# A change to a kernel

A Trainium2 kernel in raw Bass. Each change is traced through the code before it is run; then its result is given, and at the end why.

## The inputs

From the reference program:

~~~python
kernel_name = 'mk_adaln_d1_jaxref_r4_cf4cc1'
~~~

The reference program's inputs, by name, type and shape:

~~~text
L0_attn_x: float32 [4, 2048, 256]
L0_attn_Wq: float32 [256, 256]
L0_attn_Wk: float32 [256, 256]
L0_attn_Wv: float32 [256, 256]
L0_attn_Wo: float32 [256, 256]
L0_ffn_norm_gamma: float32 [256]
L0_ffn_slot_norm_gamma: float32 [256]
L0_ffn_slot_embeds: float32 [8, 128, 256]
L0_ffn_w1: float32 [8, 256, 1024]
L0_ffn_b1: float32 [8, 1024]
L0_ffn_w2: float32 [8, 1024, 256]
L0_ffn_b2: float32 [8, 256]
L0_c: float32 [4, 256]
L0_wmod: float32 [256, 1536]
~~~

## The kernel

This version passes the check below. Parts that the changes do not touch are left out, as marked.

~~~python
import concourse.bass as bass
from concourse import mybir
from contextlib import ExitStack
import numpy as np
B, T, D = 4, 2048, 256
H, HD = 16, 16
P = 128
NT = T // P
NC = 4
CH = T // NC
KD = D // P
E, S, HID = 8, 128, 1024
M = E * S
JH = HID // P
# ... lines 15 to 66 left out
FIRST_MAX = [next(m for m, x in enumerate(MAXES) if x[0] == k) for k in range(NK)]
# ... lines 68 to 83 left out
def after_units(last, behind):
    out = {}
    for i, u in enumerate(last):
# ... lines 87 to 90 left out
EVAC_AFTER = after_units(LAST_UNIT_OF_CHUNK, EVAC_BEHIND)
TURN_AFTER = after_units(LAST_UNIT_OF_CHUNK, TURN_BEHIND)
GATHER_AFTER = after_units(LAST_UNIT_OF_CHUNK, GATHER_BEHIND)
ESLOTS = 4
QU = 2 * NC
RSETS = 5
SETS_OF_BATCH = [5, 3, 3, 3]
def set_of(b, i):
    return i % SETS_OF_BATCH[b]
def set_parked(b, i):
    before = [(d, j) for d in range(b + 1) for j in range(QU) if d < b or j <= i]
    return 32 * sum(set_of(d, j) == set_of(b, i) for d, j in before)
def adaln_block(nc, x, Wq, Wk, Wv, Wo, norm_gamma, slot_gamma, slot_embeds, w1, b1, w2, b2, cond, wmod,
# ... lines 104 to 106 left out
    x1_park = nc.dram_tensor("x1_park", (B, P, NT * D), f32, kind="Internal").ap()
    q_park = nc.dram_tensor("q_parts", (PROWS, H, T), bf16, kind="Internal").ap()
    k_park = nc.dram_tensor("k_parts", (PROWS + PARTS, H, T), bf16, kind="Internal").ap()
    mod_park = nc.dram_tensor("modulation", (B, 4 * D), f32, kind="Internal").ap()
    nc.disable_value_cache = True
    ctx = ExitStack()
    with ctx:
        def sb(name, shape, dt=f32):
            return ctx.enter_context(nc.sbuf_tensor(name, shape, dt))
        def sem(name):
            return ctx.enter_context(nc.semaphore(name))
        snT = sb("snT", [P, KD, M])
        wqkT = sb("wqkT", [P, KD, 4, P])
        wvT = sb("wvT", [P, KD, D])
# ... lines 121 to 135 stand in the diff
        mv = sb("mv", [P, NT, 2])
        rstd = sb("rstd", [P, NT])
        ssq = sb("ssq", [P, NT])
        rnorm = sb("rnorm", [P, NT])
# ... lines 140 to 153 left out
        R1 = sb("R1", [P, 16384])
# ... lines 155 to 157 left out
        def view(r, a, n, dt=f32):
            v = r[:, a:a + n]
            return v if dt == f32 else v.bitcast(dt)
        kst = [view(R1, 8192 * i, 4096, bf16).rearrange("p (h t) -> p h t", h=HG) for i in range(2)]
        qst = [view(R1, 8192 * i + 4096, 4096, bf16).rearrange("p (h t) -> p h t", h=HG) for i in range(2)]
        Eb = [view(R2, 2048 * i, 2048).rearrange("p (h t) -> p h t", h=HG) for i in range(ESLOTS)]
        vall = view(R2, 8192, NT * H * VC).rearrange("p (t h c) -> p t h c", t=NT, h=H)
        outT = [view(R2, 12800 + 512 * i, 512) for i in range(2)]
        otok = view(R4, 0, 4096).rearrange("p (t d) -> p t d", d=D)
        xres = view(R1, 4096, 4096).rearrange("p (t d) -> p t d", d=D)
        xh = view(R4, 0, 4096).rearrange("p (t d) -> p t d", d=D)
        hT = view(R1, 8192, 4096).rearrange("p (k t) -> p k t", k=KD)
        rope = [view(R4, 0, 2048), view(R4, 2048, 2048), view(R3, 0, 2048), view(R2, 14336, 2048), view(R2, 4096, 2048)]
        rope_prod = [v.rearrange("p (n t) -> p n t", t=CH) for v in rope]
        rope_out = [v[:, 0:1024] for v in rope]
        rope_part = [[v[:, 1024 + 512 * j:1536 + 512 * j].bitcast(bf16) for j in range(2)] for v in rope]
        rope_rest = [v[:, 0:512].bitcast(bf16) for v in rope]
        rope_parts = [v[:, 1024:2048].bitcast(bf16).rearrange("p (x t) -> p x t", t=CH) for v in rope]
# ... lines 176 to 181 stand in the diff
        negMb = view(R3, 2048, 1024)
        rdb = view(R3, 3072, 1024)
        slotsT = view(R3, 0, 2048).rearrange("p (k m) -> p k m", k=KD)
        eo = view(R3, 2048, E * (D + 1)).rearrange("p (e d) -> p e d", e=E)
        NR = 3
        w1s = [view(R1, 4096 * i, 2048).rearrange("p (k h) -> p k h", k=KD) for i in range(NR)]
        w2s = [view(R1, 4096 * i + 2048, 2048).rearrange("p (j d) -> p j d", j=JH) for i in range(NR)]
        b2b = view(R1, 12288, 2048).rearrange("p (e d) -> p e d", e=E)
        hTe = [view(R1, 14336 + 1024 * i, 1024).rearrange("p (j s) -> p j s", j=JH) for i in range(2)]
        x1 = view(R1, 12288, 4096).rearrange("p (t d) -> p t d", d=D)
        pw = view(R2, 0, 2048).rearrange("p (w r d) -> p w r d", w=4, r=2)
        pse = view(R2, 2048, 2048).rearrange("p (e d) -> p e d", e=E)
        wmod_sb = view(R2, 4096, 3072).rearrange("p (k n) -> p k n", k=KD)
        psg = view(R2, 7168, 256)
        pb1 = view(R2, 7424, 128)
        pc = view(R2, 7552, 256)
        pmaskT = view(R2, 7808, 128)
        psq = view(R2, 7936, 256)
        psquares = view(R2, 6144, 1024, bf16).rearrange("p (e d) -> p e d", e=E)
        pmask = view(R3, 2048, 512)
        pones = view(R3, 2560, 1024, bf16)
        mrow = view(R1, 12288, 1024).rearrange("p (n d) -> p n d", d=D)
        gate_sign = view(R1, 13312, 512).rearrange("p (n d) -> p n d", d=D)
        gate_mag = view(R1, 13824, 512).rearrange("p (n d) -> p n d", d=D)
        ps = ctx.enter_context(nc.psum_tensor("ps", [P, 8, 512], f32))
# ... lines 207 to 210 left out
        s_w2 = sem("value_weights_and_masks_loaded")
        s_w3 = sem("slot_embeddings_loaded")
# ... lines 213 to 216 left out
        s_pt = sem("prologue_pe_done")
        s_pe_ = sem("prologue_evacuated")
# ... lines 219 to 234 left out
        s_te = sem("transposed_evacuated")
# ... lines 236 to 261 left out
        s_x1 = sem("x1_ready")
        s_var = sem("ln2_variances_ready")
        s_sd = sem("ln2_deviations_ready")
        s_h0 = sem("ln2_scaled")
# ... lines 266 to 271 stand in the diff
        s_Lc = sem("logits_copied")
        s_Lm = sem("logits_maxed")
        s_dg = sem("diagonal_built")
        s_bc = sem("broadcast_in_psum")
# ... lines 276 to 286 left out
        s_sT = sem("slots_ready")
# ... lines 288 to 310 left out
        def _(sp):
            sp.dma_start(ident[:, :], ident_in).then_inc(s_w, 16)
            sp.dma_start(pc[0:B, :], cond).then_inc(s_w, 16)
# ... lines 314 to 317 left out
            for w, src in enumerate((Wq, Wk)):
# ... lines 319 to 322 left out
            for w, src in ((2, Wv), (3, Wo)):
                sp.dma_start(pw[:, w, :, :], src.rearrange("(r p) d -> p r d", p=P)).then_inc(s_w2, 16)
# ... lines 325 to 333 stand in the diff
            sp.dma_start(mod_park, mrow[0:B, :, :].rearrange("p n d -> p (n d)")).then_inc(s_mpark, 16)
            def qkv_transfers(b):
                for c in range(NC):
                    tokens = slice(c * CH, (c + 1) * CH)
                    for qk in range(2):
# ... lines 339 to 344 left out
                        sp.dma_start(park[:, third:third + 2, tokens],
                                     rope_rest[set_of(b, i)].rearrange("p (x t) -> p x t", t=CH)).then_inc(s_pk[set_of(b, i)], 16)
# ... lines 347 to 355 left out
            for b in range(B):
                def load_bias(k):
                    g, c = divmod(k, NC)
                    sp.wait_ge(s_mxf, b * MU + (ROWS_AT[k] + 1 + NMX))
                    for h in range(HG):
                        sp.dma_start(qst[g % 2][KROWS:BROWS, h, c * CH:(c + 1) * CH],
                                     nrow[4 * PARTS * h:4 * PARTS * (h + 1), k % 3, :]).then_inc(s_bias[k % 3], 16)
                for k in range(NK):
                    load_bias(k)
                    if k == 0:
                        sp.wait_ge(s_o, b * NT) if b else None
                        sp.dma_start(modb[:, :, :].rearrange("p n d -> p (n d)"), mod_park[b:b + 1, :].to_broadcast([P, 4 * D])
                                     ).then_inc(s_modl, 16)
                sp.wait_ge(s_st, b * SU + (LAST_UNIT_OF_CHUNK[3 * NC - 1] + 1))
                sp.dma_start(xres, x[b].rearrange("(t p) d -> p t d", p=P)).then_inc(s_xr, 16)
                for c in range(NC):
                    sp.wait_ge(s_x1, b * 8 + 2 * c + 2)
                    sp.dma_start(x1_park[b, :, 1024 * c:1024 * c + 1024],
                                 xres[:, 4 * c:4 * c + 4, :].rearrange("p t d -> p (t d)")).then_inc(s_park, 16)
                def load_expert(e):
                    sp.dma_start(w1s[e % NR], w1[e].rearrange("(k p) h -> p k h", p=P)).then_inc(s_ew[e % NR], 16)
                    sp.dma_start(w2s[e % NR], w2[e].rearrange("(j p) d -> p j d", p=P)).then_inc(s_ew[e % NR], 16)
                for e in range(NR):
                    sp.wait_ge(s_sl, b * 16 + 4 * (e + 1))
                    load_expert(e)
                sp.wait_ge(s_sl, b * 16 + 16)
                sp.dma_start(b2b, b2.rearrange("(o e) d -> o e d", o=1).to_broadcast([P, E, D])).then_inc(s_b2, 16)
                if b + 1 < B:
                    load_x(b + 1)
                for e in range(NR, E):
                    sp.wait_ge(s_y, b * 8 + e - NR + 1)
                    load_expert(e)
                sp.wait_ge(s_eo, b * 8 + 8)
                sp.wait_ge(s_park, (b + 1) * 64)
                for c in range(NC):
                    sp.dma_start(x1[:, 4 * c:4 * c + 4, :].rearrange("p t d -> p (t d)"),
                                 x1_park[b, :, 1024 * c:1024 * c + 1024]).then_inc(s_x1r[c], 16)
                if b + 1 < B:
                    qkv_transfers(b + 1)
            sp.wait_ge(s_out, B * 16 * NC)
            sp.wait_ge(s_park, B * 16 * NC)
        @block.tensor
        def _(pe):
            mm, tr = nc.tensor.matmul, nc.tensor.transpose
            pe.wait_ge(s_w, 32)
            pe.wait_ge(s_wqk, 64)
            for w in range(2):
                for k in range(KD):
                    for r in range(2):
                        last = tr(ps[:, w, (2 * k + r) * P:(2 * k + r + 1) * P], pw[:, w, r, k * P:(k + 1) * P], ident[:, :])
            last.then_inc(s_pt, 1)
            pe.wait_ge(s_silu, 1)
            for k in range(KD):
                last = tr(ps[:, 4, k * B:k * B + B], pc[0:B, k * P:(k + 1) * P], ident[0:B, 0:B])
# ... lines 410 to 418 stand in the diff
                    last = mm(ps[0:B, 2 + n, :], siluT[:, f, :], wmod_sb[:, f, (n + 1) * 512:(n + 2) * 512],
                              start=f == 0, stop=f == 1)
            last.then_inc(s_modp, 1)
            def turn_xhat(b, c):
                pe.wait_ge(s_xh, b * NC + c + 1)
                for k in range(KD):
                    if c:
                        pe.wait_ge(s_te, b * 24 + 2 * c + k - 1)
                    for r in range(4):
                        last = tr(ps[:, 6 + k, r * P:(r + 1) * P], xh[:, 4 * c + r, k * P:(k + 1) * P], ident[:, :])
                    last.then_inc(s_tp, 1)
            def project(b, i):
                c, qk = divmod(i, 2)
                if qk == 0:
                    pe.wait_ge(s_te, b * 24 + 2 * c + 2)
                if c:
                    pe.wait_ge(s_rab, b * QU + i - 1)
                elif b and qk:
                    pe.wait_ge(s_eo, b * E)
                elif b == 0 and qk == 0:
                    pe.wait_ge(s_mrow, 1)
                for f in range(2):
                    for k in range(KD):
                        last = mm(ps[:, 2 + 2 * qk + f, :], wqkT[:, k, 2 * qk + f, :],
                                  hT[:, k, c * CH:(c + 1) * CH], start=k == 0, stop=k == 1)
                last.then_inc(s_qk, 1)
            def max_unit(b, m):
# ... lines 446 to 465 left out
                elif kind == "diag":
                    mm(ps[:, bank, :], identb[:, :], maskb[:, :, :].rearrange("p r t -> p (r t)"),
                       start=True, stop=True)
                    for i in range(4):
                        last = mm(ps[:, bank, i * P:(i + 1) * P], qt(4 * c + i), kt(4 * c + i, 1),
                                  start=False, stop=True, skip_group_check=True)
                elif kind == "odd":
                    mm(ps[:, bank, 0:P], qt(4 * c + 1), kt(4 * c, 1), start=True, stop=True)
                    last = mm(ps[:, bank, P:4 * P], qt(4 * c + 3), kt(4 * c, 3), start=True, stop=True)
                elif kind == "even":
                    last = mm(ps[:, bank, 0:2 * P], qt(4 * c + 2), kt(4 * c, 2), start=True, stop=True)
                else:
                    last = mm(ps[:, bank, :], qt(4 * c + r), kt(4 * kc, 4), start=True, stop=True)
                last.then_inc(s_mx, 1)
            def combine(b, n):
                if n == 0:
                    pe.wait_ge(s_eo, b * E + E)
                    pe.wait_ge(s_ec, b * E + E)
                    if b + 1 < B:
                        pe.wait_ge(s_te, (b + 1) * 24 + 8)
                else:
                    pe.wait_ge(s_o, b * NT + n - 1)
                for e in range(E):
                    last = mm(ps[:, 6 + n % 2, 0:D + 1], EcT[:, e, n * P:(n + 1) * P], eo[:, e, :],
                              start=e == 0, stop=e == E - 1)
                last.then_inc(s_cm, 1)
            for c in range(NC):
# ... lines 493 to 505 stand in the diff
                def values(i):
                    if i >= 2:
                        pe.wait_ge(s_vf, b * 8 + i - 1)
                    elif i == 0:
                        if b:
                            pe.wait_ge(s_o, b * NT)
                        else:
                            pe.wait_ge(s_pe_, 3)
                    for r in range(2):
                        t = 2 * i + r
                        for k in range(KD):
                            last = mm(ps[:, 6 + i % 2, r * D:(r + 1) * D], hT[:, k, t * P:(t + 1) * P], wvT[:, k, :],
                                      start=k == 0, stop=k == 1)
                    last.then_inc(s_v, 1)
                def score_unit(u):
# ... lines 521 to 528 left out
                    for i in range(n):
                        last = mm(bank[:, i * w:(i + 1) * w], kst[g % 2][0:BROWS, h0 + i, j * P:(j + 1) * P],
                                  qst[g % 2][0:BROWS, h0 + i, (c + 1) * CH - w:(c + 1) * CH],
# ... lines 532 to 564 left out
                if b == 0:
                    pe.wait_ge(s_sn, 1)
                    for k in range(KD):
                        for e in range(E):
                            if k and e % 4 == 0:
                                pe.wait_ge(s_pe_, 4 + e // 4)
                            last = tr(ps[:, 6 + e // 4, (e % 4) * P:(e % 4 + 1) * P], pse[:, e, k * P:(k + 1) * P], ident[:, :])
                            if e % 4 == 3:
                                last.then_inc(s_pt, 1)
                    pe.wait_ge(s_pe_, 7)
                pe.wait_ge(s_zero, 1)
                mm(ps[:, 6, :], zerosb[:, :], maskb[:, :, :].rearrange("p r t -> p (r t)"), start=True, stop=True)
# ... lines 577 to 589 left out
                def turn_output(c):
                    for k in range(KD):
                        if c:
                            pe.wait_ge(s_te, b * 24 + 8 + 2 * c + k - 1)
                        for r in range(4):
                            last = tr(ps[:, k, r * P:(r + 1) * P], otok[:, 4 * c + r, k * P:(k + 1) * P], ident[:, :])
                        last.then_inc(s_tp, 1)
                pe.wait_ge(s_on, (b + 1) * NK)
                pe.wait_ge(s_ex, (b + 1) * SU)
                for c in range(NC):
                    turn_output(c)
                pe.wait_ge(s_wog, b + 1)
                for c in range(NC):
                    pe.wait_ge(s_te, b * 24 + 8 + 2 * c + 2)
                    for pr in range(2):
                        i = 2 * c + pr
                        if c:
                            pe.wait_ge(s_x1, b * 8 + i - 1)
                        for r in range(2):
                            t = 4 * c + 2 * pr + r
                            for k in range(KD):
                                last = mm(ps[:, 2 + pr, r * D:(r + 1) * D], OT[:, k, t * P:(t + 1) * P], wogT[:, k, :],
# ... lines 612 to 622 stand in the diff
                    pe.wait_ge(s_Lc, b * 16 + 4 * c + 4)
                    if v >= 2:
                        pe.wait_ge(s_ltc, b * 32 + v - 1)
                    for r in range(4):
                        last = tr(ps[:, 2 + v % 2, r * P:(r + 1) * P], L[:, 4 * c + r, e * P:(e + 1) * P], ident[:, :])
                    last.then_inc(s_lt, 1)
                turn_xn(0)
                for n in range(NT):
                    if n % 4 == 0:
                        pe.wait_ge(s_te, b * 24 + 16 + n // 2 + 2)
                    if n >= 2:
                        pe.wait_ge(s_Lc, b * 16 + n - 1)
                    for mh in range(2):
                        for k in range(KD):
                            last = mm(ps[:, 4 + 2 * (n % 2) + mh, :], xnT[:, k, n * P:(n + 1) * P],
                                      snT[:, k, mh * 512:(mh + 1) * 512], start=k == 0, stop=k == 1)
                    last.then_inc(s_L, 1)
                    if n % 4 == 2 and n < 12:
                        turn_xn(n // 4 + 1)
                    if n >= 4:
                        turn_logits(2 * (n - 4))
                        turn_logits(2 * (n - 4) + 1)
                for v in range(24, 32):
                    turn_logits(v)
                def broadcast(i):
# ... lines 648 to 650 left out
                    mm(ps[:, 4 + i % 2, :], ones[:, :], diag[:, :, :].rearrange("p r t -> p (r t)"),
                       start=True, stop=True).then_inc(s_bc, 1)
                pe.wait_ge(s_ltc, b * 32 + 32)
# ... lines 654 to 659 stand in the diff
                            last = mm(ps[:, 2 * k + mh, :], xn[:, n, k * P:(k + 1) * P], L[:, n, mh * 512:(mh + 1) * 512],
                                      start=n == 0, stop=n == NT - 1)
                    last.then_inc(s_sl, 1)
# ... lines 663 to 666 left out
                pe.wait_ge(s_sT, b * 4 + 4)
                def hidden(e):
# ... lines 669 to 671 left out
                    for j in range(JH):
                        for k in range(KD):
                            last = mm(ps[:, 2 * (e % 2) + j // 4, (j % 4) * P:(j % 4 + 1) * P],
                                      w1s[e % NR][:, k, j * P:(j + 1) * P], slotsT[:, k, e * P:(e + 1) * P],
                                      start=k == 0, stop=k == 1)
                    last.then_inc(s_h, 1)
                def expert_out(e):
# ... lines 679 to 681 left out
                    for j in range(JH):
                        last = mm(ps[:, 4 + e % 2, 0:D], hTe[e % 2][:, j, :], w2s[e % NR][:, j, :],
                                  start=j == 0, stop=j == JH - 1)
# ... lines 685 to 712 left out
        def _(act):
            A = nc.scalar.activation
            act.dma_start(wmod_sb, wmod.rearrange("(k p) n -> p k n", p=P)).then_inc(s_wm, 16)
            for j, src in enumerate((rope_cos, rope_sin)):
                act.dma_start(table[:, j, :], src.rearrange("(h i) t -> i h t", i=HD // 2)).then_inc(s_tab, 16)
            act.wait_ge(s_w, 32)
            A(psq[0:B, :], pc[0:B, :], ACT.Exp, scale=-1.0).then_inc(s_silu_e, 1)
            act.wait_ge(s_pt, 1)
            for w in range(2):
                for k in range(KD):
                    last = nc.scalar.copy(wqkT[:, k, 2 * w:2 * w + 2, :].rearrange("p r t -> p (r t)"),
                                          ps[:, w, k * 256:(k + 1) * 256])
            last.then_inc(s_pe_, 1)
            act.wait_ge(s_pt, 2)
            nc.scalar.copy(siluT[:, :, :].rearrange("p k b -> p (k b)"), ps[:, 4, 0:KD * B]).then_inc(s_pe_, 1)
            def ln1_deviation(b):
                act.wait_ge(s_var1, (b + 1) * NC)
                A(rstd[:, :], mv[:, :, 1], ACT.Sqrt, bias=epsc[:, 0:1]).then_inc(s_sd1, 1)
            def modulated(b, c):
# ... lines 732 to 738 stand in the diff
                nc.scalar.copy(rope_part[set_of(b, i)][qk], rope_out[set_of(b, i)]).then_inc(s_p0, 1)
                act.wait_ge(s_r2, b * QU + i + 1)
                nc.scalar.copy(rope_part[set_of(b, i)][1 - qk], rope_out[set_of(b, i)]).then_inc(s_p1, 1)
# ... lines 742 to 746 left out
                parts(0, i)
            act.wait_ge(s_pt, 3)
# ... lines 749 to 756 stand in the diff
            act.wait_ge(s_pss, 1)
            A(ssq[:, 0:E], ssq[:, 0:E], ACT.Sqrt).then_inc(s_psd, 1)
            for b in range(B):
                for i in range(8):
                    act.wait_ge(s_v, b * 8 + i + 1)
                    nc.scalar.copy(vall[:, 2 * i:2 * i + 2, :, 0:HD],
                                   ps[:, 6 + i % 2, :].rearrange("p (t h d) -> p t h d", t=2, h=H)).then_inc(s_vf, 1)
                def evacuate(k):
# ... lines 765 to 767 left out
                    nc.scalar.copy(outT[k % 2], ps[:, 6, :]).then_inc(s_ev, 1)
                if b == 0:
# ... lines 770 to 776 stand in the diff
                    act.wait_ge(s_st, b * SU + (u + 1))
                    A(Eb[s % ESLOTS][:, h0:h0 + n, 0:w], ps[:, u % NST, 0:n * w].rearrange("p (n w) -> p n w", n=n),
                      ACT.Exp, scale=SCALE).then_inc(s_ex, 1)
# ... lines 780 to 790 left out
                for c in range(NC):
                    for k in range(KD):
                        act.wait_ge(s_tp, b * 24 + 8 + 2 * c + k + 1)
                        nc.scalar.copy(OT[:, k, c * CH:(c + 1) * CH], ps[:, k, :]).then_inc(s_te, 1)
                def deviation(c):
                    act.wait_ge(s_var, b * 4 + c + 1)
                    A(rstd[:, 4 * c:4 * c + 4], mv[:, 4 * c:4 * c + 4, 1], ACT.Sqrt, bias=epsc[:, 0:1]).then_inc(s_sd, 1)
                def norms(c):
                    act.wait_ge(s_h1, b * 4 + c + 1)
                    for r in range(4):
                        t = 4 * c + r
                        last = A(R2[:, t * D:(t + 1) * D], xn[:, t, :], ACT.Square,
                                 accum_out=ssq[:, t:t + 1])
                    last.then_inc(s_osq, 1)
                    act.wait_ge(s_osq, b * 4 + c + 1)
                    A(ssq[:, 4 * c:4 * c + 4], ssq[:, 4 * c:4 * c + 4], ACT.Sqrt).then_inc(s_sq, 1)
                def xnT_chunk(c):
# ... lines 808 to 831 stand in the diff
                    nc.scalar.copy(EcT[:, e, c * CH:(c + 1) * CH], ps[:, 2 + v % 2, :]).then_inc(s_ltc, 1)
                for n in range(3, NT):
# ... lines 834 to 839 stand in the diff
                        turned_logits(2 * (n - 4))
                        turned_logits(2 * (n - 4) + 1)
                for v in range(24, 32):
                    turned_logits(v)
                def broadcast(i):
# ... lines 845 to 847 left out
                    elif i < 6:
                        dst = negcb[:, (i - 2) * 512:(i - 1) * 512]
                    else:
                        dst = rdb[:, (i - 6) * 512:(i - 5) * 512]
                    nc.scalar.copy(dst, ps[:, 4 + i % 2, :]).then_inc(s_be, 1)
# ... lines 853 to 855 left out
                for n in range(NT):
# ... lines 857 to 860 left out
                    A(L[:, n, :], L[:, n, :], ACT.Exp).then_inc(s_ed, 1)
# ... lines 862 to 874 left out
                def combine_exponential(e):
                    act.wait_ge(s_lsub, b * 8 + e + 1)
                    A(EcT[:, e, :], EcT[:, e, :], ACT.Exp).then_inc(s_ec, 1)
# ... lines 878 to 880 left out
                for e in range(E):
# ... lines 882 to 884 left out
                    for j in range(JH):
                        last = A(hTe[e % 2][:, j, :], ps[:, 2 * (e % 2) + j // 4, (j % 4) * P:(j % 4 + 1) * P], ACT.Gelu,
                                 bias=b1T[:, e * JH + j:e * JH + j + 1])
# ... lines 888 to 911 left out
        def _(pool):
            G = nc.gpsimd
            G.memset(pones[0:PARTS * H, :], 1.0).then_inc(s_one, 1)
            G.memset(zerosb[:, :], 0.0).then_inc(s_zero, 1)
            G.memset(ones[:, :], 1.0).then_inc(s_zero, 1)
            def third_part(b, i):
                pool.wait_ge(s_p1, b * QU + i + 1)
                G.tensor_tensor(out=rope_rest[set_of(b, i)], in0=rope_out[set_of(b, i)], in1=rope_part[set_of(b, i)][1 - i % 2],
                                op=ALU.subtract).then_inc(s_p2[i % 2], 1)
            def rotate(b, i):
                pool.wait_ge(s_rab, b * QU + i + 1)
                v = rope_prod[set_of(b, i)]
                G.tensor_tensor(out=v[:, 0, :], in0=v[:, 0, :], in1=v[:, 3, :], op=ALU.subtract)
                G.tensor_tensor(out=v[:, 1, :], in0=v[:, 1, :], in1=v[:, 2, :], op=ALU.add).then_inc(s_rr, 1)
# ... lines 926 to 933 left out
            for b in range(B):
                if b:
                    pool.wait_ge(s_cm, b * NT)
                G.memset(vall[:, :, :, HD:VC], 1.0).then_inc(s_vone, 1)
                for c in range(NC):
                    pool.wait_ge(s_h0, b * 4 + c + 1)
# ... lines 940 to 945 stand in the diff
                if b + 1 < B:
                    rope_units(b + 1)
        @block.vector
        def _(dve):
            V = nc.vector
            n_own = [0]
            def link(ins):
                n_own[0] += 1
                ins.then_inc(s_dvb, 1)
                dve.wait_ge(s_dvb, n_own[0])
# ... lines 956 to 958 left out
            V.tensor_copy(identb[:, :], ident[:, :])
            dve.wait_ge(s_silu_e, 1)
            link(V.tensor_scalar(psq[0:B, :], psq[0:B, :], 1.0, None, ALU.add))
            link(V.reciprocal(psq[0:B, :], psq[0:B, :]))
            V.tensor_tensor(out=pc[0:B, :], in0=pc[0:B, :], in1=psq[0:B, :], op=ALU.mult).then_inc(s_silu, 1)
            def statistics(src, c, done):
# ... lines 965 to 967 left out
                link(last)
# ... lines 969 to 972 left out
            def normalised(dst, src, t):
                return V.tensor_scalar(dst[:, t, :], src[:, t, :], mv[:, t, 0:1], rstd[:, t:t + 1], ALU.subtract, ALU.mult)
# ... lines 975 to 1006 left out
            def reduce_unit(b, m):
# ... lines 1008 to 1020 left out
                elif kind == "odd":
                    mx(of[:, 1, 1:2], ps[:, bank, 0:P])
                    last = mx(of[:, 3, 1:2], ps[:, bank, P:4 * P])
                elif kind == "even":
# ... lines 1025 to 1040 left out
                dve.wait_ge(s_own_nm, at + 4)
                V.tensor_tensor(out=negp[:, :, 2, :], in0=negr[:, :, :], in1=negp[:, :, 1, :], op=ALU.subtract).then_inc(s_nm, 1)
            for c in range(NC):
# ... lines 1044 to 1051 stand in the diff
            link(V.tensor_copy(mrow[0:B, 3, :], ps[0:B, 3, D:2 * D]))
            gates, sign, mag = mrow[0:B, 0:4:3, :], gate_sign[0:B, :, :], gate_mag[0:B, :, :]
            link(V.tensor_scalar(sign, gates, 0.0, 2.0, ALU.is_ge, ALU.mult))
            link(V.scalar_tensor_tensor(out=mag, in0=gates, scalar=-1.0, in1=gates, op0=ALU.mult, op1=ALU.max))
            link(V.tensor_scalar(mag, mag, 0.25, None, ALU.max))
            V.scalar_tensor_tensor(out=gates, in0=sign, scalar=-1.0, in1=mag, op0=ALU.add, op1=ALU.mult).then_inc(s_mrow, 1)
# ... lines 1058 to 1061 left out
            for i in range(2, QU):
                products(0, i)
                remainder(0, i - 1)
                if i % 2:
# ... lines 1066 to 1079 stand in the diff
            link(V.tensor_scalar(rnorm[:, 0:E], rnorm[:, 0:E], float(D) ** 0.5, None, ALU.mult))
            for e in range(E):
                last = V.scalar_tensor_tensor(out=pse[:, e, :], in0=pse[:, e, :], scalar=rnorm[:, e:e + 1], in1=psg,
                                              op0=ALU.mult, op1=ALU.mult)
            last.then_inc(s_sn, 1)
            for b in range(B):
                def gather(k):
# ... lines 1087 to 1092 left out
                    V.reciprocal(rden[:, :, :], src[:, :, :, HD]).then_inc(s_own_rd, 1)
                    dve.wait_ge(s_own_rd, b * NK + (k + 1))
                    V.tensor_tensor(out=otok[:, 4 * c:4 * c + 4, HG * HD * g:HG * HD * (g + 1)].rearrange("p t (h d) -> p t h d", h=HG),
                                    in0=src[:, :, :, 0:HD], in1=rden[:, :, :].unsqueeze(3).to_broadcast([P, 4, HG, HD]),
                                    op=ALU.mult).then_inc(s_on, 1)
# ... lines 1098 to 1101 left out
                for u in range(SU):
# ... lines 1103 to 1105 left out
                    for k in GATHER_AFTER.get(u, ()):
                        gather(k)
                        if k == NC:
                            dve.wait_ge(s_modl, (b + 1) * 16)
                            V.tensor_tensor(out=wogT[:, :, :], in0=woT[:, :, :], in1=modb[:, 0:1, :].to_broadcast([P, KD, D]),
                                            op=ALU.mult).then_inc(s_wog, 1)
                gather(NK - 1)
                dve.wait_ge(s_xr, b * 16 + 16)
                def ln2(c):
                    for i in (2 * c, 2 * c + 1):
# ... lines 1116 to 1146 stand in the diff
                    dve.wait_ge(s_ltc, b * 32 + v + 1)
                    V.tensor_reduce(maxM[:, e, c:c + 1], EcT[:, e, c * CH:(c + 1) * CH], AX.X, ALU.max).then_inc(s_lmx, 1)
                for n in range(NT):
                    dve.wait_ge(s_Lc, b * 16 + n + 1)
                    V.tensor_reduce(negc[:, n:n + 1], L[:, n, :], AX.X, ALU.max, negate=True).then_inc(s_Lm, 1)
# ... lines 1152 to 1156 left out
                def build_diag(col, i):
                    if i:
                        dve.wait_ge(s_bc, b * 8 + i)
                    V.tensor_tensor(out=diag[:, :, :], in0=ident[:, :].unsqueeze(1).to_broadcast([P, 4, P]),
                                    in1=col.unsqueeze(2).to_broadcast([P, 4, P]), op=ALU.mult).then_inc(s_dg, 1)
# ... lines 1162 to 1167 left out
                for n in range(NT):
                    if n % 3 != 2:
                        V.tensor_tensor(out=L[:, n, :], in0=L[:, n, :], in1=negMb, op=ALU.add).then_inc(s_eds, 1)
                    if 1 <= n <= 4:
                        build_diag(negc[:, 4 * n - 4:4 * n], n + 1)
                    if n >= 8:
# ... lines 1174 to 1177 left out
                        V.tensor_tensor(out=EcT[:, e, :], in0=EcT[:, e, :], in1=negcb, op=ALU.add).then_inc(s_lsub, 1)
                link(V.tensor_tensor(out=dsum[:, :], in0=dsum2[:, :, 0], in1=dsum2[:, :, 1], op=ALU.add))
                link(V.reciprocal(dsum[:, :], dsum[:, :]))
                build_diag(dsum[:, 0:4], 6)
                build_diag(dsum[:, 4:8], 7)
                dve.wait_ge(s_be, b * 8 + 8)
# ... lines 1184 to 1191 stand in the diff
                    dve.wait_ge(s_y, b * 8 + e + 1)
                    V.tensor_tensor(out=eo[:, e, 0:D], in0=ps[:, 4 + e % 2, 0:D], in1=b2b[:, e, :], op=ALU.add).then_inc(s_eo, 1)
                dve.wait_ge(s_b2, b * 16 + 16)
                for e in range(E):
                    if b + 1 < B:
# ... lines 1197 to 1199 left out
                        elif e == 4:
# ... lines 1201 to 1203 left out
                def out_tile(n):
# ... lines 1205 to 1208 left out
                    link(V.reciprocal(rcd[:, n % 2:n % 2 + 1], ps[:, bank, D:D + 1]))
                    link(V.scalar_tensor_tensor(out=tmp[n % 2], in0=ps[:, bank, 0:D], scalar=rcd[:, n % 2:n % 2 + 1],
                                                in1=modb[:, 3, :], op0=ALU.mult, op1=ALU.mult))
                    V.tensor_tensor(out=x1[:, n, :], in0=x1[:, n, :], in1=tmp[n % 2], op=ALU.add).then_inc(s_o, 1)
                if b + 1 < B:
# ... lines 1214 to 1234 left out
def _constants():
# ... lines 1236 to 1240 left out
    return {"rope_cos": np.cos(ang).astype(np.float32), "rope_sin": np.sin(ang).astype(np.float32),
            "ident": np.eye(P, dtype=np.float32), "mask": np.tile(tri, (1, 4)), "maskT": np.ascontiguousarray(tri.T)}
# ... lines 1243 to 1258 left out
~~~

## The check

Each version is built for the chip and then run in the instruction-level simulator with its race detector on. The run must end, and the outputs must be finite and agree with the reference within bounds. A version can fail by a data race, a semaphore race, a deadlock, NaN or inf, wrong values, a read of memory that it has not written, or a refusal by the build. The simulator fills memory that was never written with NaN and refuses most reads of bytes that still belong to an earlier tile.

## Change 1, to the kernel above

~~~diff
--- before.py
+++ after.py
@@ -121,15 +121,15 @@
         woT = sb("woT", [P, KD, D])
         wogT = sb("wogT", [P, KD, D])
         modb = sb("modb", [P, 4, D])
-        modcol = sb("modcol", [P, 4, B])
+        modcol = sb("modcol", [P, 8, B])
         ident = sb("ident", [P, P])
         identb = sb("identb", [P, P], bf16)
         maskTb = sb("maskTb", [P, HG, P], bf16)
         maskb = sb("maskb", [P, 4, P], bf16)
         zerosb = sb("zerosb", [P, P], bf16)
         ones = sb("ones", [P, P])
-        gam16 = sb("gam16", [P, D])
-        b1T = sb("b1T", [P, E * JH])
+        gamcol = sb("gamcol", [P, KD])
+        b1T = sb("b1T", [P, E * JH + KD])
         siluT = sb("siluT", [P, KD, B])
         epsc = sb("epsc", [P, 1])
         stats = sb("stats", [P, NT, 6])
@@ -176,6 +176,7 @@
         OT = view(R3, 0, 4096).rearrange("p (k t) -> p k t", k=KD)
         xn = otok
         xnT = OT
+        xhat2 = view(R1, 12288, 4096).rearrange("p (t d) -> p t d", d=D)
         L = view(R1, 0, 16384).rearrange("p (n m) -> p n m", m=M)
         EcT = view(R2, 0, 16384).rearrange("p (e t) -> p e t", e=E)
         negcb = view(R3, 0, 2048)
@@ -266,6 +267,8 @@
         s_h1 = sem("ln2_modulated")
         s_osq = sem("own_squares_summed")
         s_sq = sem("squares_summed")
+        s_nx = sem("ln2_normalised")
+        s_rn = sem("inverse_norms_ready")
         s_xn = sem("xn_ready")
         s_park = sem("x1_parked")
         s_L = sem("logits_in_psum")
@@ -325,9 +328,9 @@
             sp.dma_start(pmask, mask_in).then_inc(s_w2, 16)
             sp.dma_start(pmaskT, maskT_in).then_inc(s_w2, 16)
             sp.dma_start(pb1[0:E * JH, :], b1.rearrange("e (j p) -> (e j) p", p=P)).then_inc(s_w2, 16)
+            sp.dma_start(pb1[E * JH:E * JH + KD, :], norm_gamma.rearrange("(k p) -> k p", p=P)).then_inc(s_w2, 16)
             sp.dma_start(pse, slot_embeds.rearrange("e s d -> s e d")).then_inc(s_w3, 16)
             sp.dma_start(psg, slot_gamma.rearrange("(o d) -> o d", o=1).to_broadcast([P, D])).then_inc(s_w3, 16)
-            sp.dma_start(gam16[:, :], norm_gamma.rearrange("(o d) -> o d", o=1).to_broadcast([P, D])).then_inc(s_w3, 16)
             sp.wait_ge(s_one, 1)
             sp.dma_start(k_park[PROWS:PROWS + PARTS, :, :].rearrange("r h t -> (r h) t"), pones[0:PARTS * H, :]).then_inc(s_ones, 16)
             sp.wait_ge(s_mrow, 1)
@@ -410,9 +413,9 @@
             last.then_inc(s_pt, 1)
             pe.wait_ge(s_pe_, 2)
             pe.wait_ge(s_wm, 16)
-            for q in range(4):
+            for i, q in enumerate((0, 1, 6, 7, 2, 3, 8, 9)):
                 for f in range(KD):
-                    mm(ps[:, 4, P + q * B:P + q * B + B], wmod_sb[:, f, q * P:(q + 1) * P], siluT[:, f, :],
+                    mm(ps[:, 4, P + i * B:P + i * B + B], wmod_sb[:, f, q * P:(q + 1) * P], siluT[:, f, :],
                        start=f == 0, stop=f == 1)
             for n in range(2):
                 for f in range(KD):
@@ -493,13 +496,13 @@
                 turn_xhat(0, c)
             for i in range(QU):
                 project(0, i)
-            pe.wait_ge(s_w2, 80)
+            pe.wait_ge(s_w2, 96)
             for w in (2, 3):
                 for k in range(KD):
                     for r in range(2):
                         tr(ps[:, w - 2, (2 * k + r) * P:(2 * k + r + 1) * P], pw[:, w, r, k * P:(k + 1) * P], ident[:, :])
             pe.wait_ge(s_te, 8)
-            tr(ps[:, 7, 0:E * JH], pb1[0:E * JH, :], ident[0:E * JH, 0:E * JH]).then_inc(s_pt, 1)
+            tr(ps[:, 7, 0:E * JH + KD], pb1[0:E * JH + KD, :], ident[0:E * JH + KD, 0:E * JH + KD]).then_inc(s_pt, 1)
             for m in range(EARLY):
                 max_unit(0, m)
             for b in range(B):
@@ -612,11 +615,11 @@
                                           start=k == 0, stop=k == 1)
                         last.then_inc(s_pj, 1)
                 def turn_xn(c):
-                    pe.wait_ge(s_xn, b * 4 + c + 1)
+                    pe.wait_ge(s_nx, b * 4 + c + 1)
                     for k in range(KD):
                         pe.wait_ge(s_te, b * 24 + 16 + 2 * c + k - (1 if c else k))
                         for r in range(4):
-                            last = tr(ps[:, k, r * P:(r + 1) * P], xn[:, 4 * c + r, k * P:(k + 1) * P], ident[:, :])
+                            last = tr(ps[:, k, r * P:(r + 1) * P], xhat2[:, 4 * c + r, k * P:(k + 1) * P], ident[:, :])
                         last.then_inc(s_tp, 1)
                 def turn_logits(v):
                     c, e = divmod(v, E)
@@ -654,6 +657,8 @@
                 broadcast(0)
                 broadcast(1)
                 for n in range(NT):
+                    if n % 4 == 0:
+                        pe.wait_ge(s_xn, b * 4 + n // 4 + 1)
                     pe.wait_ge(s_ed, b * 16 + n + 1)
                     for k in range(KD):
                         for mh in range(2):
@@ -732,7 +737,7 @@
                 for k in range(KD):
                     act.wait_ge(s_tp, b * 24 + 2 * c + k + 1)
                     A(hT[:, k, c * CH:(c + 1) * CH], ps[:, 6 + k, :], ACT.Identity, bias=modcol[:, k, b:b + 1],
-                      scale=modcol[:, 2 + k, b:b + 1]).then_inc(s_te, 1)
+                      scale=modcol[:, 4 + k, b:b + 1]).then_inc(s_te, 1)
             def parts(b, i):
                 qk = i % 2
                 act.wait_ge(s_rr, b * QU + i + 1)
@@ -749,8 +754,8 @@
             for w, dst in ((0, wvT), (1, woT)):
                 for k in range(KD):
                     nc.scalar.copy(dst[:, k, :], ps[:, w, k * 256:(k + 1) * 256])
-            nc.scalar.copy(b1T[:, :], ps[:, 7, 0:E * JH]).then_inc(s_pe_, 1)
-            act.wait_ge(s_w3, 48)
+            nc.scalar.copy(b1T[:, :], ps[:, 7, 0:E * JH + KD]).then_inc(s_pe_, 1)
+            act.wait_ge(s_w3, 32)
             for e in range(E):
                 last = A(psquares[:, e, :], pse[:, e, :], ACT.Square, accum_out=ssq[:, e:e + 1])
             last.then_inc(s_pss, 1)
@@ -770,7 +775,7 @@
                     for k in range(KD):
                         for n in range(2):
                             act.wait_ge(s_pt, 4 + 2 * k + n)
-                            nc.scalar.copy(snT[:, k, n * 512:(n + 1) * 512], ps[:, 6 + n, :]).then_inc(s_pe_, 1)
+                            A(snT[:, k, n * 512:(n + 1) * 512], ps[:, 6 + n, :], ACT.Identity, scale=gamcol[:, k:k + 1]).then_inc(s_pe_, 1)
                 for u, (s, h0, n, w) in enumerate(UNITS):
                     if u == FIRST_UNIT[s] and s >= ESLOTS:
                         act.wait_ge(s_pvq, b * NSTEP + (s + 1 - ESLOTS))
@@ -808,24 +813,27 @@
                     act.wait_ge(s_pj, b * 8 + 2 * c + 2)
                     for k in range(KD):
                         act.wait_ge(s_tp, b * 24 + 16 + 2 * c + k + 1)
-                        nc.scalar.copy(xnT[:, k, c * CH:(c + 1) * CH], ps[:, k, :]).then_inc(s_te, 1)
+                        A(xnT[:, k, c * CH:(c + 1) * CH], ps[:, k, :], ACT.Identity, bias=modcol[:, 2 + k, b:b + 1],
+                          scale=modcol[:, 6 + k, b:b + 1]).then_inc(s_te, 1)
                 def logits_tile(n):
                     act.wait_ge(s_L, b * 16 + n + 1)
+                    if n % 4 == 0:
+                        act.wait_ge(s_rn, b * 4 + n // 4 + 1)
                     buf = 4 + 2 * (n % 2)
-                    nc.scalar.copy(L[:, n, :], ps[:, buf:buf + 2, :].rearrange("p n t -> p (n t)")).then_inc(s_Lc, 1)
+                    A(L[:, n, :], ps[:, buf:buf + 2, :].rearrange("p n t -> p (n t)"), ACT.Identity, scale=rnorm[:, n:n + 1]
+                      ).then_inc(s_Lc, 1)
                 deviation(0)
+                xnT_chunk(0)
+                norms(0)
                 deviation(1)
-                norms(0)
+                logits_tile(0)
+                norms(1)
+                logits_tile(1)
                 deviation(2)
-                xnT_chunk(0)
-                norms(1)
-                logits_tile(0)
+                logits_tile(2)
+                xnT_chunk(1)
+                norms(2)
                 deviation(3)
-                logits_tile(1)
-                norms(2)
-                logits_tile(2)
-                norms(3)
-                xnT_chunk(1)
                 def turned_logits(v):
                     act.wait_ge(s_lt, b * 32 + v + 1)
                     c, e = divmod(v, E)
@@ -834,6 +842,8 @@
                     if n == 4:
                         act.wait_ge(s_park, b * 64 + 64)
                     logits_tile(n)
+                    if n == 3:
+                        norms(3)
                     if n in (6, 10):
                         xnT_chunk(n // 4 + 1)
                     if n >= 4:
@@ -940,6 +950,11 @@
                     v = xn[:, 4 * c:4 * c + 4, :]
                     G.tensor_tensor(out=v, in0=v, in1=modb[:, 1:2, :].to_broadcast([P, 4, D]),
                                     op=ALU.add).then_inc(s_h1, 1)
+                for c in range(NC):
+                    pool.wait_ge(s_rn, b * 4 + c + 1)
+                    v = xn[:, 4 * c:4 * c + 4, :]
+                    G.tensor_tensor(out=v, in0=v, in1=rnorm[:, 4 * c:4 * c + 4].unsqueeze(2).to_broadcast([P, 4, D]),
+                                    op=ALU.mult).then_inc(s_xn, 1)
                 pool.wait_ge(s_be, b * 8 + 2)
                 for n in range(2, NT, 3):
                     G.tensor_tensor(out=L[:, n, :], in0=L[:, n, :], in1=negMb, op=ALU.add).then_inc(s_edg, 1)
@@ -1044,8 +1059,8 @@
                 ln1_statistics(0, c)
             ln1_norm(0)
             dve.wait_ge(s_modp, 1)
-            V.tensor_copy(modcol[:, 0:2, :].rearrange("p q b -> p (q b)"), ps[:, 4, P:P + 2 * B])
-            V.tensor_scalar(modcol[:, 2:4, :].rearrange("p q b -> p (q b)"), ps[:, 4, P + 2 * B:P + 4 * B], 1.0, None, ALU.add
+            V.tensor_copy(modcol[:, 0:4, :].rearrange("p q b -> p (q b)"), ps[:, 4, P:P + 4 * B])
+            V.tensor_scalar(modcol[:, 4:8, :].rearrange("p q b -> p (q b)"), ps[:, 4, P + 4 * B:P + 8 * B], 1.0, None, ALU.add
                             ).then_inc(s_mod, 1)
             V.tensor_copy(mrow[0:B, 0:2, :].rearrange("p n d -> p (n d)"), ps[0:B, 2, :])
             V.tensor_scalar(mrow[0:B, 2, :], ps[0:B, 3, 0:D], 1.0, None, ALU.add)
@@ -1066,14 +1081,15 @@
                     third_of_k(i // 2 - 1)
             remainder(0, QU - 1)
             third_of_k(NC - 1)
-            dve.wait_ge(s_w2, 80)
+            dve.wait_ge(s_w2, 96)
             V.tensor_copy(maskb[:, :, :].rearrange("p r t -> p (r t)"), pmask)
             V.tensor_copy(maskTb[:, :, :], pmaskT.unsqueeze(1).to_broadcast([P, HG, P])).then_inc(s_id, 1)
             V.sem_inc(s_mxf, NMX)
             for m in range(EARLY):
                 reduce_unit(0, m)
-            dve.wait_ge(s_w3, 48)
-            V.tensor_scalar(gam16[:, :], gam16[:, :], float(D) ** 0.5, None, ALU.mult)
+            dve.wait_ge(s_w3, 32)
+            dve.wait_ge(s_pe_, 3)
+            V.tensor_scalar(gamcol[:, :], b1T[:, E * JH:E * JH + KD], float(D) ** 0.5, None, ALU.mult)
             dve.wait_ge(s_psd, 1)
             link(V.tensor_scalar(rnorm[:, 0:E], ssq[:, 0:E], 1e-12, None, ALU.max))
             link(V.reciprocal(rnorm[:, 0:E], rnorm[:, 0:E]))
@@ -1116,31 +1132,29 @@
                         dve.wait_ge(s_pj, b * 8 + i + 1)
                         v = xres[:, 2 * i:2 * i + 2, :].rearrange("p t d -> p (t d)")
                         V.tensor_tensor(out=v, in0=ps[:, 2 + i % 2, :], in1=v, op=ALU.add).then_inc(s_x1, 1)
-                    dve.wait_ge(s_te, b * 24 + 8 + 2 * c + 2)
                     dve.wait_ge(s_x1, b * 8 + 2 * c + 2)
                     statistics(xres, c, s_var)
                     dve.wait_ge(s_sd, b * 4 + c + 1)
                     link(V.reciprocal(rstd[:, 4 * c:4 * c + 4], rstd[:, 4 * c:4 * c + 4]))
                     for r in range(4):
-                        last = normalised(xn, xres, 4 * c + r)
-                    link(last)
-                    v = xn[:, 4 * c:4 * c + 4, :]
-                    V.tensor_tensor(out=v, in0=v, in1=modb[:, 2:3, :].to_broadcast([P, 4, D]),
-                                    op=ALU.mult).then_inc(s_h0, 1)
+                        last = normalised(xhat2, xres, 4 * c + r)
+                    last.then_inc(s_nx, 1)
+                def scaled(c):
+                    dve.wait_ge(s_te, b * 24 + 8 + 2 * c + 2)
+                    dve.wait_ge(s_nx, b * 4 + c + 1)
+                    V.tensor_tensor(out=xn[:, 4 * c:4 * c + 4, :], in0=xhat2[:, 4 * c:4 * c + 4, :],
+                                    in1=modb[:, 2:3, :].to_broadcast([P, 4, D]), op=ALU.mult).then_inc(s_h0, 1)
                 def rms(c):
                     dve.wait_ge(s_sq, b * 4 + c + 1)
                     sl = slice(4 * c, 4 * c + 4)
                     link(V.tensor_scalar(rnorm[:, sl], ssq[:, sl], 1e-12, None, ALU.max))
-                    link(V.reciprocal(rnorm[:, sl], rnorm[:, sl]))
-                    for r in range(4):
-                        t = 4 * c + r
-                        last = V.scalar_tensor_tensor(out=xn[:, t, :], in0=xn[:, t, :], scalar=rnorm[:, t:t + 1], in1=gam16[:, :],
-                                                      op0=ALU.mult, op1=ALU.mult)
-                    last.then_inc(s_xn, 1)
+                    V.reciprocal(rnorm[:, sl], rnorm[:, sl]).then_inc(s_rn, 1)
                 ln2(0)
+                scaled(0)
                 for c in range(1, NC):
                     ln2(c)
                     rms(c - 1)
+                    scaled(c)
                 rms(NC - 1)
                 def slot_max(v):
                     c, e = divmod(v, E)
@@ -1184,8 +1198,9 @@
                 dve.wait_ge(s_sl, b * 16 + 16)
                 for k in range(KD):
                     for mh in range(2):
-                        V.tensor_tensor(out=slotsT[:, k, mh * 512:(mh + 1) * 512], in0=ps[:, 2 * k + mh, :],
-                                        in1=rdb[:, mh * 512:(mh + 1) * 512], op=ALU.mult).then_inc(s_sT, 1)
+                        V.scalar_tensor_tensor(out=slotsT[:, k, mh * 512:(mh + 1) * 512], in0=ps[:, 2 * k + mh, :],
+                                               scalar=gamcol[:, k:k + 1], in1=rdb[:, mh * 512:(mh + 1) * 512],
+                                               op0=ALU.mult, op1=ALU.mult).then_inc(s_sT, 1)
                 dve.wait_ge(s_sT, b * 4 + 4)
                 link(V.memset(eo[:, :, D:D + 1], 1.0))
                 def expert_bias(e):
~~~

### Trace

1. The diff, hunk by hunk.
 - `modcol` grows to 8 columns of B; `gam16` becomes `gamcol [P, KD]`; `b1T` gains KD columns.
 - New view `xhat2` on R1 columns 12288 to 16383.
 - New semaphores `s_nx`, `s_rn`.
 - SP: `norm_gamma` now goes to `pb1` rows 64 and 65 under `s_w2`; the `gam16` load leaves `s_w3`.
 - PE prologue: eight modulation column blocks in bank 4; the `s_w2` wait is 96; the `pb1` transpose is 66 wide in bank 7.
 - PE `turn_xn`: waits `s_nx` and reads `xhat2`. The slot matmuls gain a wait on `s_xn`.
 - ACT: `modulated` scale index; `b1T` copy width; `s_w3` wait 32; `snT` scaled by `gamcol`; `xnT_chunk` applies the modulation; `logits_tile` waits `s_rn` and scales by `rnorm`; the order of `deviation`, `xnT_chunk`, `norms`, `logits_tile` is rewritten.
 - Pool: four multiplies of `xn` by `rnorm`, raising `s_xn`.
 - DVE: `modcol` evacuation, `gamcol` build, `ln2` split into `ln2` and `scaled`, `rms` shortened, `slotsT` scaled by `gamcol`.

2. Load counts. `s_w2` takes Wv, Wo, mask, maskT, b1: five transfers, 80. With gamma it is six, 96, and both waits say 96. `s_w3` takes `pse` and `psg`: 32, and both waits say 32. `pb1` row count is E*JH + KD = 64 + 2 = 66, within 128 partitions and within its 128 columns. Counts agree.

3. Modulation columns. Blocks `(0, 1, 6, 7, 2, 3, 8, 9)` of 128 land at bank 4 columns 128 to 159. The first four (16 columns) are the two shifts, the last four the two scales; DVE copies `P:P + 4 * B` to `modcol[:, 0:4]` and adds 1 to the rest in `modcol[:, 4:8]`. LN1 reads bias k, scale 4+k; LN2 reads bias 2+k, scale 6+k. The earlier row path puts the columns from 512 on into `mrow`, so 768 to 1023 (blocks 6, 7) are `mrow` row 1 and 1024 to 1279 (blocks 8, 9) are row 2, used as shift and scale. The indices match.

4. Is `gamcol` ready before use? It reads `b1T[:, 64:66]` after `s_pe_ >= 3`, the increment on the `b1T` copy. ACT reads `gamcol` for `snT` after `s_pt >= 4`, from PE transposes after `s_sn`, which DVE raises later behind several `link` waits. The source is covered, and the consumer sits behind DVE work issued later.

5. Does `xhat2` overlap live data? R1 12288 to 16383 is `qst[1]`, and also L tiles 12 to 15. `ln2(0)` writes after `s_pj`, which PE raises only past `pe.wait_ge(s_ex, (b + 1) * SU)`, so all score reads of `qst[1]` are done. For L tile 12, ACT waits `s_L >= b*16 + 13` and `s_rn >= b*4 + 4`. The first lies behind evacuation of the last `turn_xn`; the second comes from `rms(3)`, which needs `norms(3)`, which needs Pool's `s_h1` after `scaled(3)`. Both kinds of reader have finished.

6. Is the new order of queues in the LN2 phase free of a cycle? Take b = 0. PE, after `turn_output`, runs
 `pe.wait_ge(s_x1, b * 8 + i - 1)` for each projection with c > 0, and only after all eight projections calls `turn_xn(0)`.
 - i = 0, 1: no `s_x1` wait; `s_pj` reaches 2.
 - i = 2, 3, 4, 5: need `s_x1` 1, 2, 3, 4.
 - i = 6, 7: need 5 and 6.
 `s_x1` is raised in `ln2(c)` for i = 2c and 2c+1. Values 5 and 6 therefore come from `ln2(2)`, so `turn_xn(0)` cannot start before DVE is inside `ln2(2)`.

7. DVE order after the change: `ln2(0)`, `scaled(0)`, `ln2(1)`, `rms(0)`, `scaled(1)`, `ln2(2)`, and so on. Within `ln2(0)`: `s_x1` = 2, statistics raise `s_var` = 1, then a wait for `s_sd >= 1`; ACT's `deviation(0)` gives it. `xhat2` chunk 0 is written, `s_nx` = 1. `scaled(0)` needs `s_te >= 10`, supplied by the OT evacuations. `ln2(1)`: i = 2 and 3 raise `s_x1` to 4, statistics raise `s_var` to 2, then
 `dve.wait_ge(s_sd, b * 4 + c + 1)` needs `s_sd >= 2`, which is `deviation(1)`.

8. ACT order after the change: `deviation(0)`, `xnT_chunk(0)`, `norms(0)`, `deviation(1)`. `xnT_chunk(0)` waits `s_pj >= 2`, met, and then
 `act.wait_ge(s_tp, b * 24 + 16 + 2 * c + k + 1)` = 17. Before that point `s_tp` has 8 from `turn_xhat(0, c)` and 8 from `turn_output`, in total 16. The 17th increment is the first half of `turn_xn(0)`. `turn_xhat` for the next batch cannot fill it, because `combine` and the next batch's work stand after the slot computation of this one, which itself needs `xnT`.

9. Close the circle with numbers. ACT stands in `xnT_chunk(0)` for `s_tp` 17. PE stands at projection i = 6 with `s_x1` = 4, needing 5. DVE stands in `ln2(1)` for `s_sd` 2. ACT issues `deviation(1)` only after `xnT_chunk(0)`. Could ACT pass over its wait? The Trainium skill's PSUM page gives the ScalarE and VectorE queues as strict FIFO, and its TensorE page has MATMULs in program order, with only LDWEIGHTS pulled ahead. No engine can jump the line. Even if `deviation(1)` were available, `rms(0)` needs `s_sq` 1 from `norms(0)`, also behind `xnT_chunk(0)`, and `ln2(2)` stands after `rms(0)`. The cycle closes twice.

10. Did the old order have it? Old ACT ran `deviation(0)`, `deviation(1)`, `norms(0)`, `deviation(2)`, then `xnT_chunk(0)`. DVE passed `ln2(1)` and `rms(0)`, entered `ln2(2)`, and raised `s_x1` to 6; PE finished i = 7 and `turn_xn(0)`. The moved call is what makes the circle, and no hunk changes the PE projection loop.

11. Remaining places. Pool multiplies `xn` chunk c after `s_rn`, which follows ACT's squares through `s_sq`, and PE waits `s_xn` before the slot matmuls: ordered. Pool operands are all SBUF. `norms(3)` writes R2 3072 to 4095 before any `turned_logits` on the same queue, and itself waits on `s_osq`. The arithmetic is sound too: gamma times 16 is moved into `snT` and `slotsT`, and the inverse norm scales each logit row.

12. Weighing. The counts, indices and overlaps close. One fault remains, met in batch 0 on every schedule: ACT waits for PE's `turn_xn(0)`, PE for DVE's `ln2(2)`, DVE for ACT's `deviation(1)`. No input value or timing affects it. The forecast is a deadlock in the LN2 phase of the first batch.

Verdict before the run: it deadlocks (chance of passing: 2 in 100).

### Result

The version deadlocked.

~~~text
DeadlockException: Deadlock detected!
simulate(): machine quiescent with 68 timeline(s) still parked — deadlock:
  core 0 I-21724: parked on SemWait { wait: SyncWait { sync_type: semaphore, id: 129, ant_name: Some("transposed_in_psum"), wait_mode: sem_ge_imm, wait_value: Some(17), wait_reg: None }, receive_overhead_ns: 8 }
  core 0 I-232: parked on SemWait { wait: SyncWait { sync_type: semaphore, id: 168, ant_name: Some("x1_ready"), wait_mode: sem_ge_imm, wait_value: Some(6), wait_reg: None }, receive_overhead_ns: 0 }
  core 0 I-27415: parked on SemWait { wait: SyncWait { sync_type: semaphore, id: 171, ant_name: Some("ln2_scaled"), wait_mode: sem_ge_imm, wait_value: Some(2), wait_reg: None }, receive_overhead_ns: 35 }
[cut]
~~~

## Trying a fix

Steps 8 and 9 found it: `transposed_in_psum` 17 is ACT in `xnT_chunk(0)`. SP's `x1_ready` 6 needs `ln2(2)`; Pool's `ln2_scaled` 2 needs `scaled(1)`. The printed list is cut. A repair must put `norms(0)` and `deviation(1)` ahead of `xnT_chunk(0)`.

~~~diff
--- before.py
+++ after.py
@@ -824,7 +824,7 @@
                       ).then_inc(s_Lc, 1)
                 deviation(0)
-                xnT_chunk(0)
                 norms(0)
                 deviation(1)
+                xnT_chunk(0)
                 logits_tile(0)
                 norms(1)
~~~

`norms(0)` needs only `scaled(0)` and Pool's add; `deviation(1)` then lets DVE pass `ln2(1)` and `rms(0)` and raise `s_x1` to 6 in `ln2(2)`, so PE reaches `turn_xn(0)`. Later ACT calls keep their order, and `deviation(3)` still precedes tile 3, which guards banks 2 and 3. No count or space changes. The remaining risk is a race or wrong values in later phases that the deadlock hid. Chance of passing: 87 in 100.

The patched version passed the check.

The pass confirms that the reordered ACT calls cure the wait cycle and that no later fault stops this check; the patched version was not run on a chip. No semaphore wait is added. It gives up the change's placing of `xnT_chunk(0)` before `norms(0)` and `deviation(1)`. "A repair must put" is too strong: PE could instead call `turn_xn(0)` before projection 6.

## Why change 1 failed

The rule comes from the code's waits and in-order issue: a wait at the head of one engine's queue holds everything behind it, including what its own producer needs. The passing kernel ran `deviation(1)`, `norms(0)` and `deviation(2)` before `xnT_chunk(0)`. The Trainium skill's PSUM page gives strict FIFO for ScalarE and VectorE, so a chip would likely hang too (inferred, not run).

The trace in hindsight. The forecast of a deadlock was right, by the real cause. Step 9 decided it, resting on the counts in steps 6 to 8, and these hold when recounted. The first result settles that the cycle is met in batch 0, but left the later overlaps of steps 5 and 11 untested. The patched version ran through them in all batches and passed, which agrees with those steps. The calls of `turn_xhat` for the next batch stand in left-out lines, so step 8's statement of their place could not be read from the printed code; the reported wait for `transposed_in_psum` 17 shows that none had filled the count.

To carry over. When a consumer such as `xnT_chunk(0)` is moved earlier in one engine's order, list what its producer engine must finish first, and check that none of that needs work now queued behind the moved call, here `norms(0)` and `deviation(1)`.
